# A change to a kernel

A Trainium2 kernel in raw Bass. Each change is traced through the code before it is run; then its result is given, and at the end why.

## The inputs

The reference program's inputs, by name, type and shape:

~~~text
L0_attn_X: float32 [2, 1024, 256]
L0_attn_ln_g: float32 [256]
L0_attn_ln_b: float32 [256]
L0_attn_Wq: float32 [256, 256]
L0_attn_bq: float32 [256]
L0_attn_Wk: float32 [256, 256]
L0_attn_bk: float32 [256]
L0_attn_Wv: float32 [256, 256]
L0_attn_bv: float32 [256]
L0_attn_Wo: float32 [256, 256]
L0_attn_bo: float32 [256]
L0_ffn_U: float32 [8, 256, 64]
L0_ffn_V: float32 [8, 64, 256]
L0_ffn_W1: float32 [256, 256]
L0_ffn_b1: float32 [256]
L0_ffn_W2: float32 [256, 8]
L0_ffn_b2: float32 [8]
~~~

## The kernel

This version passes the check below.

~~~python
from contextlib import ExitStack
import concourse.bass as bass
from concourse import mybir
ALU = mybir.AluOpType
ACT = mybir.ActivationFunctionType
AX = mybir.AxisListType
F32 = mybir.dt.float32
BF16 = mybir.dt.bfloat16
I32 = mybir.dt.int32
P = 128
HEADS = 16
DH = 16
HPG = 4
VW = 32
CHUNK = 512
TPC = CHUNK // P
LN_EPS = 1e-5
MASKED = -1e30
RSQRT_MAGIC = float(0x5F3759DF)
DVE_RING, ACT_RING = 4, 3
STACKS = 4
PROBS = 3
TERMS, PARTS = 6, 3
ROWS = TERMS * DH
RES = 3
def max_units(tiles):
    units = []
    for t in range(tiles):
        for k0 in range(0, (t + 1) * P, CHUNK):
            w = min(CHUNK, (t + 1) * P - k0)
            n = 4 if w == P else 2 if w == 2 * P else 1
            units += [(t, k0, w, tuple(range(j, j + n)), k0 + w == (t + 1) * P) for j in range(0, HPG, n)]
    return units
def block_units(tiles, g, c):
    mine = [u for u, unit in enumerate(max_units(tiles)) if unit[0] // TPC == c]
    if g == c == 0:
        mine.sort(key=lambda u: max_units(tiles)[u][3][-1] >= HPG // 2)
    return mine
def score_steps(tiles):
    return [(c, kt, max(kt * P, c * CHUNK), kt == TPC * (c + 1) - 1)
            for c in range(tiles // TPC) for kt in range(TPC * (c + 1))]
def attention_order(b, groups, tiles, beside):
    chunks = tiles // TPC
    units, steps = max_units(tiles), score_steps(tiles)
    blocks = [(i - c, c) for i in range(groups + chunks - 1) for c in range(chunks) if 0 <= i - c < groups]
    blocks = [(0, 0), (1, 0), (0, 1), (2, 0), (1, 1), (3, 0), (2, 1), (3, 1)]
    todo = [(g, u) for g, c in blocks for u in block_units(tiles, g, c)]
    at = [(g, s) for g, c in blocks for s, step in enumerate(steps) if step[0] == c]
    first_step = [at.index((g, min(s for s, step in enumerate(steps) if step[0] == c))) for g, c in blocks]
    needed = [sum(units[u][0] // TPC == c for u in range(len(units))) for _, c in blocks]
    needed = [sum(needed[:i + 1]) for i in range(len(blocks))]
    course = [(0, needed[0] + 6), (first_step[1], needed[1] + 12), (first_step[2] - 1, needed[2] + 1), (first_step[-1] - 3, needed[-1])]
    order, issued, due = [], 0, []
    def issue_max(upto):
        nonlocal issued
        if issued == len(todo) and due:
            order.append(("rows", b, *due.pop(0)[1:]))
        while issued < min(upto, len(todo)):
            g, u = todo[issued]
            order.append(("max", b, g, u))
            issued += 1
            if issued in needed:
                g, c = blocks[needed.index(issued)]
                order.append(("split", b, g, c))
                due.append((issued + (3 if b or issued > needed[0] else 0), g, c))
            while due and issued >= due[0][0]:
                order.append(("rows", b, *due.pop(0)[1:]))
    def target(k):
        for (k0, n0), (k1, n1) in zip(course, course[1:]):
            if k < k1:
                return n0 + (n1 - n0) * (k - k0) / (k1 - k0)
        return len(todo)
    issue_max(course[0][1])
    opening, order = order, []
    for k in range(len(at) + 3):
        for j in range(HPG):
            if k < len(at):
                if j == 0 and k in first_step:
                    n = first_step.index(k)
                    issue_max(needed[n])
                    while due and blocks.index(due[0][1:]) <= n:
                        order.append(("rows", b, *due.pop(0)[1:]))
                order.append(("score", b, *at[k], j))
            issue_max(int(target(k + (j + 1) / HPG)))
            for behind, when, kind in ((2, 0, "drain"), (3, 1, "turn")):
                if j == when and 0 <= k - behind < len(at) and steps[at[k - behind][1]][3]:
                    order.append((kind, b, at[k - behind][0], steps[at[k - behind][1]][0]))
            more = beside.get(k, [])
            order += more[j * len(more) // HPG:(j + 1) * len(more) // HPG]
        if 0 < k <= len(at):
            order.append(("value", b, *at[k - 1]))
            g, s = at[k - 1]
    return opening, order
def with_parts(order):
    out, pending, age = [], None, 0
    for ev in order:
        if pending and ev[0] == "stack":
            out.append(pending)
            pending = None
        out.append(ev)
        age += 1
        if pending and (ev[0] == "qk" or age > 3):
            out.append(pending)
            pending = None
        if ev[0] == "qk":
            pending, age = ("part", *ev[1:]), 0
    return out
def woven(*lists):
    at = sorted(((i + 0.5) / len(l), n, i) for n, l in enumerate(lists) for i in range(len(l)))
    return [lists[n][i] for _, n, i in at]
def program_order(batches, groups, tiles, parts):
    C = tiles // TPC
    ks, pairs = range(parts), range(0, tiles, 2)
    def chunk_tiles(c):
        return range(c * TPC, (c + 1) * TPC)
    def begin(b, c):
        return ([("xt", b, c, k) for k in ks] + [("qk", b, m, c, w) for m in ks for w in range(2)]
                + [("stack", b, 0, c)])
    def residual(b, c):
        return [("ot", b, c, k) for k in ks] + [
            ("r1", b, t) for t in pairs if t in chunk_tiles(c)] + [("ln2", b, c * TPC, TPC)]
    def mixture(b, c):
        return ([("x1t", b, c, k) for k in ks], [("h", b, c, k) for k in ks] + [("lg", b, c), ("weigh", b, c)])
    def maps(b, c):
        ts = chunk_tiles(c)
        o = [[("vx", b, t)] * (t in ts) + [("avt", b, t - 1)] * (t - 1 in ts) + [("u", b, t - 2)] * (t - 2 in ts)
             for t in range(ts[0], ts[-1] + 3)]
        return [e for part in o for e in part]
    half = len(pairs) // 2
    vs = [[("v", b, t) for t in pairs] for b in range(batches)]
    third = [[("ln3", b, c * TPC, TPC) for c in range(C)] for b in range(batches)]
    order = ([("load", 0)] + [("ln1", 0, c * TPC, TPC) for c in range(C)] + begin(0, 0) + [("stack", 0, 1, 0)]
             + begin(0, 1)[:parts] + vs[0][:2])
    for b in range(batches):
        nb = b + 1
        res = [residual(b, c) for c in range(C)]
        mix = [mixture(b, c) for c in range(C)]
        m = [maps(b, c) for c in range(C)]
        beside = {35: res[0][:parts], 36: res[0][parts:parts + 1], 37: res[0][parts + 1:], 41: mix[0][0], 42: mix[0][1][:parts], 43: mix[0][1][parts:], 44: [("alpha", b, 0)] + m[0][:1], 45: m[0][1:2],
                  46: m[0][2:4], 47: m[0][4:6], 48: m[0][6:7], 49: m[0][7:8], 50: m[0][8:9]}
        if nb < batches:
            beside[30] = [("early", nb)]
            beside[38] = [("ln1", nb, 0, TPC)]
            beside[49] = m[0][7:8] + [("xt", nb, 0, k) for k in ks]
            beside[43] += [("ln1", nb, TPC, TPC)]
        if b == 0:
            beside[9] = [("fold", 0)]
        for k, t in zip((13, 17, 21, 25), pairs):
            beside[k] = [("bo", b, t)]
        for k, g, c in ((2, 2, 0), (4, 1, 1), (11, 3, 0), (15, 2, 1), (22, 3, 1)):
            beside[k] = [("stack", b, g, c)] + beside.get(k, [])
        opening, rest = attention_order(b, groups, tiles, beside)
        qks = begin(b, 1)[parts:]
        if b == 0:
            at_split = opening.index(("split", 0, 0, 0))
            order += qks + woven(opening[:at_split], vs[0][2:3]) + [opening[at_split]] + vs[0][3:] + opening[at_split + 1:]
        else:
            order += qks[:3] + woven(qks[3:-1], before[:5], opening[:5]) + qks[-1:]
            order += woven(before[5:], opening[5:], vs[b][:1]) + third[b - 1][1:] + vs[b][1:]
        order += rest
        turned, mixed = mix[1]
        ot, (r4, r6, n) = res[1][:parts], res[1][parts:]
        if nb < batches:
            first, second = begin(nb, 0), begin(nb, 1)
            before = m[1]
            qk, (here, xt, later) = first[parts:-1], (first[-1:], second[:parts], [("stack", nb, 1, 0)])
            order += qk[:1] + ot + qk[1:2] + m[0][9:10] + [r4, r6, n] + m[0][10:] + qk[2:3] + [("load", nb)]
            order += turned + qk[3:] + here + later + third[b][:1] + xt + mixed + [("alpha", b, 1)]
        else:
            order += ot + [r4, r6, n] + m[0][9:] + turned + mixed
            order += [("alpha", b, 1)] + m[1][:2] + third[b][:1] + m[1][2:-3] + [("ln3", b, TPC, 2)] + m[1][-3:] + [("ln3", b, TPC + 2, 2)]
    return order
def block_kernel(nc, x, vecs, rows, wq, wk, wv, wo, w1, w2, vt, ut, out):
    NB, S, D = x.shape
    T = S // P
    C = S // CHUNK
    KC = D // P
    E = w2.shape[1]
    ER = vt.shape[1]
    RC = ER // P
    G = HEADS // HPG
    units, steps = max_units(T), score_steps(T)
    U, ST = len(units), len(steps)
    order = with_parts(program_order(NB, G, T, KC))
    x_v = x.rearrange("b (t p) d -> b p t d", p=P)
    out_v = out.rearrange("b (t p) d -> b p t d", p=P)
    with ExitStack() as ctx:
        def sb(name, shape, dt=F32):
            return ctx.enter_context(nc.sbuf_tensor(name, shape, dt))
        def sem(name):
            return ctx.enter_context(nc.semaphore(name))
        w_qk = sb("w_qk", [P, KC, 2, D])
        w_v = sb("w_v", [P, KC, D])
        w_o = sb("w_o", [P, KC, D])
        w_1 = sb("w_1", [P, KC, D])
        w_2 = sb("w_2", [P, KC, E])
        v_t = sb("v_t", [P, KC, ER])
        u_t = sb("u_t", [P, RC, D])
        cols = sb("cols", [P, 5, KC])
        flat = sb("flat", [P, 2 * D + E])
        bv = sb("bv", [P, KC])
        ident = sb("ident", [P, P])
        ident_b = sb("ident_b", [P, P], BF16)
        mask = sb("mask", [P, P], BF16)
        minus = sb("minus", [P, 2], BF16)
        x_in = sb("x_in", [P, T, D])
        x1 = sb("x1", [P, T, D])
        qk_raw = sb("qk_raw", [P, 2, C, PARTS * KC * CHUNK // 2])
        res = sb("res", [P, RES, CHUNK])
        va = sb("va", [P, T, HEADS, VW])
        stq = [sb(f"stq{i}", [P, C, HPG, CHUNK], BF16) for i in range(STACKS)]
        stk = [sb(f"stk{i}", [P, C, HPG, CHUNK], BF16) for i in range(STACKS)]
        pr = [sb(f"pr{i}", [P, HPG, CHUNK]) for i in range(PROBS)]
        mx = sb("mx", [P, 2, C, C, HPG, TPC])
        mres = sb("mres", [P, HPG, TPC])
        mhl = sb("mhl", [P, 2, PARTS, HPG, TPC], BF16)
        mrow = sb("mrow", [PARTS * HPG * TPC, 2, P], BF16)
        av_raw = sb("av_raw", [P, 2, CHUNK])
        rs = sb("rs", [P, TPC, HPG])
        st6 = sb("st6", [P, T, 6])
        mv = sb("mv", [P, T, 2])
        nv = sb("nv", [P, 4, TPC])
        rstd = sb("rstd", [P, T])
        lg = sb("lg", [P, C, TPC, E])
        le = sb("le", [P, C, TPC, E])
        sm = sb("sm", [P, C, TPC])
        alpha = sb("alpha", [P, C, TPC, E])
        o_t = h_t = sb("o_t", [P, KC, CHUNK])
        x1_t = sb("x1_t", [P, KC, CHUNK])
        avx = sb("avx", [P, 2, ER])
        avt = sb("avt", [P, 2, ER])
        o_sb = y = x1
        early_x, early_xh = ([qk_raw[:, w, c, 0:TPC * D].rearrange("p (t d) -> p t d", d=D) for c in range(C)] for w in range(2))
        xt = pr[2][:].rearrange("p (c k) s -> p c k s", c=C)
        ps = ctx.enter_context(nc.psum_tensor("ps", [P, 8, CHUNK], F32))
        values_bank = ps[:, DVE_RING + ACT_RING, :]
        s_cols = sem("s_cols")
        s_flat = sem("s_flat")
        s_bv = sem("s_bv")
        s_w = {n: sem(f"s_w_{n}") for n in ("qk", "v", "o", "1", "2", "vt", "ut")}
        s_early = sem("s_early")
        s_x = [sem(f"s_x{i}") for i in range(T // 2)]
        s_ident = sem("s_ident")
        s_mask = sem("s_mask")
        s_one_minus = sem("s_one_minus")
        s_minus = sem("s_minus")
        s_ones = sem("s_ones")
        s_bo = sem("s_bo")
        s_dve = sem("s_dve")
        s_xh = sem("s_xh")
        s_act_full = sem("s_act_full")
        s_act_free = sem("s_act_free")
        s_dve_full = sem("s_dve_full")
        s_dve_free = sem("s_dve_free")
        s_high = sem("s_high")
        s_mid = sem("s_mid")
        s_low = sem("s_low")
        s_stack = [[[sem(f"s_stack{i}_{c}_{h}") for h in range(2)] for c in range(C)] for i in range(STACKS)]
        s_split = sem("s_split")
        s_rows = [sem(f"s_rows{i}") for i in range(2)]
        s_causal = sem("s_causal")
        s_value = sem("s_value")
        s_drain = sem("s_drain")
        s_x1 = sem("s_x1_done")
        s_logits = sem("s_logits")
        s_weighed = sem("s_weighed")
        s_y = sem("s_y")
        s_out = sem("s_out")
        def count(*kinds):
            return {ev: n + 1 for n, ev in enumerate(e for e in order if e[0] in kinds)}
        n_act = count("xt", "v", "score", "ot", "x1t", "h", "avt")
        n_dve = count("qk", "fold", "max", "rows", "turn", "r1", "lg", "vx", "u")
        n_high, n_part = count("qk"), count("part")
        n_ln1, n_ln2, n_ln3, n_weigh = count("ln1"), count("ln2"), count("ln3"), count("weigh")
        n_logits = count("lg")
        n_split, n_rows = count("split"), count("rows")
        n_value, n_drain = count("value"), count("drain")
        on_diagonal = [s for s, (c, kt, q0, _) in enumerate(steps) if q0 == kt * P]
        n_causal = {ev: n + 1 for n, ev in enumerate(e for e in order if e[0] == "value" and e[3] in on_diagonal)}
        LOADS = 16 * 6
        first_unit, first_of_half = set(), {}
        for g in range(G):
            for c in range(C):
                mine = block_units(T, g, c)
                first_unit.add((g, mine[0]))
                for h in range(2):
                    u = next(u for u in mine if any(j // 2 == h for j in units[u][3]))
                    first_of_half.setdefault((g, u), []).append(h)
        def act_bank(ev):
            return ps[:, DVE_RING + (n_act[ev] - 1) % ACT_RING, :]
        def dve_bank(ev):
            return ps[:, (n_dve[ev] - 1) % DVE_RING, :]
        def probs(b, g, s):
            return pr[(n_value["value", b, g, s] - 1) % PROBS]
        def xh(b, c):
            return early_xh[c] if b else pr[0][:, 2 * c:2 * c + 2].rearrange("p h (t d) -> p (h t) d", d=D)
        def stored(b):
            return sum(ev[1] < b for ev in n_ln3)
        def part(w, c, n):
            return parts(w, c)[:, n]
        def parts(w, c):
            return qk_raw[:, w, c].bitcast(BF16).rearrange("p (n m s) -> p n m s", n=PARTS, m=KC)
        def stack_of(b, g):
            return (b * G + g) % STACKS
        def last_step(c):
            return [s for s in range(ST) if steps[s][0] == c][-1]
        def span(c):
            return slice(c * CHUNK, (c + 1) * CHUNK)
        def tile(t):
            return slice(t * P, (t + 1) * P)
        block = ctx.enter_context(nc.Block())
        @block.sync
        def _(sp):
            def weight(dst, src, name):
                sp.dma_start(dst, src.rearrange("(k p) n -> p k n", p=P)).then_inc(s_w[name], 16)
            for ev in order:
                kind, b = ev[:2]
                if kind == "load":
                    for i in range(T // 2):
                        if b and i == 0:
                            sp.wait_ge(s_x1, n_ln2["ln2", b - 1, (C - 1) * TPC, TPC])
                        sp.dma_start(x_in[:, 2 * i:2 * i + 2, :], x_v[b, :, 2 * i:2 * i + 2, :]).then_inc(s_x[i], 16)
                        if b == 0 and i == 1:
                            sp.dma_start(cols[:], vecs.rearrange("p (v k) -> p v k", v=5)).then_inc(s_cols, 16)
                            weight(w_qk[:, :, 0, :], wq, "qk")
                            weight(w_qk[:, :, 1, :], wk, "qk")
                    if b == 0:
                        sp.dma_start(flat[:], rows.partition_broadcast(P)).then_inc(s_flat, 16)
                        weight(w_v[:], wv, "v")
                        for k in range(KC):
                            sp.dma_start(bv[:, k:k + 1], rows[k * P:(k + 1) * P].rearrange("(p o) -> p o", o=1)).then_inc(s_bv, 16)
                if kind == "early":
                    for g in range(G):
                        for c in range(C):
                            for h in range(2):
                                sp.wait_ge(s_stack[g][c][h], LOADS * b)
                    for c in range(C):
                        sp.dma_start(early_x[c], x_v[b, :, c * TPC:(c + 1) * TPC, :]).then_inc(s_early, 16)
                if kind == "stack":
                    _, _, g, c = ev
                    n = b * G + g
                    if n >= STACKS:
                        sp.wait_ge(s_value, n_value["value", *divmod(n - STACKS, G), ST - 1])
                    q, k = stq[stack_of(b, g)], stk[stack_of(b, g)]
                    for i in range(2):
                        head = slice((2 * g + i) * DH, (2 * g + i + 1) * DH)
                        heads = slice(2 * i, 2 * i + 2)
                        q_parts = parts(0, c)[head].rearrange("p n m s -> p n (m s)")
                        k_parts = parts(1, c)[head].rearrange("p n m s -> p n (m s)")
                        made = ((s_high, n_high["qk", b, KC - 1, c, 1]), (s_mid, n_part["part", b, KC - 1, c, 1]),
                                (s_low, n_part["part", b, KC - 1, c, 1]))
                        for part_of_q, row, terms in ((0, 0, 3), (1, 3 * DH, 2), (2, 5 * DH, 1)):
                            sp.wait_ge(*made[part_of_q])
                            q_rows, k_row = slice(row, row + terms * DH), (5 * DH, 3 * DH, 0)[part_of_q]
                            k_rows = slice(k_row, k_row + (part_of_q + 1) * DH)
                            same = q_parts[:, part_of_q:part_of_q + 1].to_broadcast([DH, terms, KC * CHUNK])
                            sp.dma_start(q[q_rows, c, heads], same).then_inc(s_stack[stack_of(b, g)][c][i], 16)
                            sp.dma_start(k[k_rows, c, heads], k_parts[:, 0:part_of_q + 1]).then_inc(s_stack[stack_of(b, g)][c][i], 16)
                    if n == 0 and c == C - 1:
                        weight(w_o[:], wo, "o")
                        weight(w_1[:], w1, "1")
                        weight(w_2[:], w2, "2")
                        weight(v_t[:], vt, "vt")
                        weight(u_t[:], ut, "ut")
                if kind == "rows":
                    _, _, g, c = ev
                    if (b, g, c) != (0, 0, 0):
                        sp.wait_ge(s_dve_free, n_dve[ev])
                        sp.dma_start(stq[stack_of(b, g)][ROWS:ROWS + PARTS, c], mrow[:, c, :]).then_inc(s_rows[c], 16)
                if kind == "ln3":
                    _, _, t, n = ev
                    sp.wait_ge(s_y, n_ln3[ev])
                    sp.dma_start(out_v[b, :, t:t + n, :], y[:, t:t + n, :]).then_inc(s_out, 16)
            sp.wait_ge(s_out, 16 * stored(NB))
        @block.gpsimd
        def _(pool):
            pool.memset(minus[:], -1.0).then_inc(s_one_minus, 1)
            pool.memset(ident[:], 0.0).then_inc(s_ident, 1)
            pool.wait_ge(s_ident, 1)
            pool.affine_select(out=ident[:], in_=ident[:], compare_op=ALU.not_equal, fill=1.0, base=0,
                               pattern=[[-1, P]], channel_multiplier=1).then_inc(s_ident, 1)
            pool.memset(ident_b[:], 0.0).then_inc(s_mask, 1)
            pool.memset(mask[:], 0.0).then_inc(s_mask, 1)
            pool.wait_ge(s_mask, 2)
            pool.affine_select(out=ident_b[:], in_=ident_b[:], compare_op=ALU.not_equal, fill=1.0, base=0,
                               pattern=[[-1, P]], channel_multiplier=1).then_inc(s_mask, 1)
            pool.affine_select(out=mask[:], in_=mask[:], compare_op=ALU.is_ge, fill=MASKED, base=0,
                               pattern=[[-1, P]], channel_multiplier=1).then_inc(s_mask, 1)
            pool.memset(va[:, :, :, DH:], 1.0).then_inc(s_ones, 1)
            for ev in order:
                kind, b = ev[:2]
                if kind == "bo":
                    pool.wait_ge(s_dve_free, n_dve["fold", 0])
                    pool.wait_ge(s_x[ev[2] // 2], 16 * (b + 1))
                    if b == 0 and ev[2] % TPC == 0:
                        pool.wait_ge(s_xh, ev[2] // TPC + 1)
                    for t in range(ev[2], ev[2] + 2):
                        pool.tensor_tensor(x_in[:, t, :], x_in[:, t, :], flat[:, D:2 * D], ALU.add).then_inc(s_bo, 1)
                if kind == "part":
                    _, _, m, c, w = ev
                    pool.wait_ge(s_mid, n_part[ev])
                    pool.tensor_tensor(part(w, c, 2)[:, m], res[:, n_part[ev] % RES], part(w, c, 1)[:, m],
                                       ALU.subtract).then_inc(s_low, 1)
                if kind == "value" and ev in n_causal:
                    _, _, g, s = ev
                    q0 = steps[s][2]
                    blk = probs(b, g, s)[:, :, q0 % CHUNK:q0 % CHUNK + P]
                    pool.wait_ge(s_act_free, n_act["score", b, g, s, HPG - 1])
                    pool.affine_select(out=blk, in_=blk, compare_op=ALU.is_ge, fill=0.0, base=0,
                                       pattern=[[0, HPG], [1, P]], channel_multiplier=-1).then_inc(s_causal, 1)
        @block.scalar
        def _(act):
            act.wait_ge(s_cols, 16)
            nc.scalar.activation(le[:, 0, 0, 0:1], cols[:, 0, 0:1], ACT.Exp)
            act.wait_ge(s_one_minus, 1)
            for i in range(STACKS):
                nc.scalar.activation(stk[i][ROWS:ROWS + PARTS].rearrange("p c h s -> p (c h s)").bitcast(F32),
                                     minus[ROWS:ROWS + PARTS, :].bitcast(F32).to_broadcast([PARTS, C * HPG * CHUNK // 2]),
                                     ACT.Copy).then_inc(s_minus, 1)
            for ev in order:
                kind, b = ev[:2]
                if kind in ("xt", "ot", "x1t", "h"):
                    _, _, c, k = ev
                    act.wait_ge(s_act_full, n_act[ev])
                    if kind == "xt":
                        ins = nc.scalar.activation(xt[:, c, k, :], act_bank(ev), ACT.Identity,
                                                   scale=cols[:, 0, k:k + 1], bias=cols[:, 1, k:k + 1])
                    elif kind == "h":
                        ins = nc.scalar.activation(h_t[:, k, :], act_bank(ev), ACT.Relu, bias=cols[:, 4, k:k + 1])
                    else:
                        ins = nc.scalar.activation((o_t if kind == "ot" else x1_t)[:, k, :], act_bank(ev), ACT.Copy)
                    ins.then_inc(s_act_free, 1)
                if ev == ("rows", 0, 0, 0):
                    act.wait_ge(s_dve_free, n_dve[ev])
                    act.dma_start(stq[0][ROWS:ROWS + PARTS, 0], mrow[:, 0, :]).then_inc(s_rows[0], 16)
                if kind == "v":
                    t = ev[2]
                    act.wait_ge(s_act_full, n_act[ev])
                    nc.scalar.activation(va[:, t:t + 2, :, 0:DH], act_bank(ev).rearrange("p (t h d) -> p t h d", t=2, h=HEADS),
                                         ACT.Copy).then_inc(s_act_free, 1)
                if kind == "qk":
                    _, _, m, c, w = ev
                    act.wait_ge(s_dve_full, n_dve[ev])
                    nc.scalar.activation(part(w, c, 0)[:, m], dve_bank(ev),
                                         ACT.Identity, bias=cols[:, 2 + w, m:m + 1]).then_inc(s_high, 1)
                if kind == "part":
                    _, _, m, c, w = ev
                    act.wait_ge(s_dve_free, n_dve["qk", b, m, c, w])
                    nc.scalar.activation(part(w, c, 1)[:, m], res[:, n_part[ev] % RES], ACT.Copy).then_inc(s_mid, 1)
                if kind == "score":
                    _, _, g, s, j = ev
                    c, kt, q0, _ = steps[s]
                    n = n_value["value", b, g, s]
                    if j == 0 and n > PROBS:
                        act.wait_ge(s_value, n - PROBS)
                    act.wait_ge(s_act_full, n_act[ev])
                    nc.scalar.activation(probs(b, g, s)[:, j, q0 - c * CHUNK:], act_bank(ev)[:, q0 - c * CHUNK:],
                                         ACT.Exp, scale=DH ** -0.5).then_inc(s_act_free, 1)
                if kind == "drain":
                    _, _, g, c = ev
                    act.wait_ge(s_value, n_value["value", b, g, last_step(c)])
                    n = n_drain[ev]
                    if n > 2:
                        before = [e for e in order if e[0] == "drain"][n - 3]
                        act.wait_ge(s_dve_full, n_dve["turn", *before[1:]])
                    nc.scalar.activation(av_raw[:, n % 2, :], values_bank, ACT.Copy).then_inc(s_drain, 1)
                if kind == "weigh":
                    c = ev[2]
                    act.wait_ge(s_logits, n_logits["lg", b, c])
                    nc.scalar.activation(le[:, c], lg[:, c], ACT.Exp).then_inc(s_weighed, 1)
                if kind == "avt":
                    t = ev[2]
                    act.wait_ge(s_act_full, n_act[ev])
                    if t >= 2:
                        act.wait_ge(s_dve_full, n_dve["u", b, t - 2])
                    nc.scalar.activation(avt[:, t % 2, :], act_bank(ev), ACT.Copy).then_inc(s_act_free, 1)
        @block.vector
        def _(dve):
            done = [0]
            def link(ins):
                done[0] += 1
                ins.then_inc(s_dve, 1)
                dve.wait_ge(s_dve, done[0])
            def make_rstd(ts):
                v, i, yy, t = (nv[:, n, :len(ts)] for n in range(4))
                span_ = slice(ts[0], ts[-1] + 1)
                link(nc.vector.tensor_scalar(v, mv[:, span_, 1], LN_EPS, None, ALU.add))
                link(nc.vector.tensor_scalar(i.bitcast(I32), v.bitcast(I32), 1, None, ALU.logical_shift_right))
                link(nc.vector.tensor_scalar(yy.bitcast(I32), i.bitcast(I32), -1.0, RSQRT_MAGIC, ALU.mult, ALU.add))
                for step in range(3):
                    link(nc.vector.tensor_tensor(t, yy, yy, ALU.mult))
                    link(nc.vector.scalar_tensor_tensor(i, t, -0.5, v, ALU.mult, ALU.mult))
                    dst = rstd[:, span_] if step == 2 else yy
                    link(nc.vector.scalar_tensor_tensor(dst, i, 1.5, yy, ALU.add, ALU.mult))
            def layer_norm(ts, dst, src, sem_):
                for t in ts:
                    ins = nc.vector.bn_stats(st6[:, t, :], src[:, t - ts[0], :])
                link(ins)
                for t in ts:
                    ins = nc.vector.bn_aggr(mv[:, t, :], st6[:, t, :])
                link(ins)
                make_rstd(ts)
                for t in ts:
                    ins = nc.vector.tensor_scalar(dst[:, t - ts[0], :], src[:, t - ts[0], :], mv[:, t, 0:1], rstd[:, t:t + 1],
                                                  ALU.subtract, ALU.mult)
                ins.then_inc(sem_, 1)
            for ev in order:
                kind, b = ev[:2]
                if kind == "ln1":
                    _, _, t, n = ev
                    if b == 0:
                        for i in range(t // 2, (t + n) // 2):
                            dve.wait_ge(s_x[i], 16)
                    else:
                        dve.wait_ge(s_early, 16 * C * b)
                    c = t // TPC
                    layer_norm(range(t, t + n), xh(b, c), early_x[c] if b else x_in[:, t:t + n], s_xh)
                if kind == "qk":
                    _, _, m, c, w = ev
                    if n_high[ev] == 1:
                        dve.wait_ge(s_cols, 16)
                        dve.wait_ge(s_flat, 16)
                    dve.wait_ge(s_high, n_high[ev])
                    if n_high[ev] > RES:
                        dve.wait_ge(s_low, n_high[ev] - RES)
                    nc.vector.scalar_tensor_tensor(
                        res[:, n_high[ev] % RES], dve_bank(ev), cols[:, 2 + w, m:m + 1],
                        part(w, c, 0)[:, m], ALU.add, ALU.subtract).then_inc(s_dve_free, 1)
                if kind == "fold":
                    dve.wait_ge(s_flat, 16)
                    dve.wait_ge(s_dve_full, n_dve[ev])
                    nc.vector.tensor_tensor(flat[:, D:2 * D], dve_bank(ev)[:, 0:D], flat[:, D:2 * D], ALU.add).then_inc(s_dve_free, 1)
                if kind == "max":
                    _, _, g, u = ev
                    t, k0, w, heads, _ = units[u]
                    dve.wait_ge(s_dve_full, n_dve[ev])
                    if (g, u) in first_unit and b * G + g >= 2:
                        dve.wait_ge(s_split, n_split["split", *divmod(b * G + g - 2, G), t // TPC])
                    dst = mx[:, g % 2, t // TPC, k0 // CHUNK, heads[0]:heads[-1] + 1, t % TPC]
                    src = dve_bank(ev)[:, 0:len(heads) * w].rearrange("p (h k) -> p h k", k=w)
                    nc.vector.tensor_reduce(dst, src, AX.X, ALU.max).then_inc(s_dve_free, 1)
                    last_max = n_dve[ev]
                if kind == "split":
                    _, _, g, c = ev
                    dve.wait_ge(s_dve_free, last_max)
                    whole = mx[:, g % 2, c, 0]
                    if c:
                        link(nc.vector.tensor_tensor(whole, mx[:, g % 2, c, 0], mx[:, g % 2, c, 1], ALU.max))
                    if b * G + g:
                        dve.wait_ge(s_dve_full, n_dve["rows", *divmod(b * G + g - 1, G), c])
                    link(nc.vector.tensor_copy(mhl[:, c, 0], whole))
                    link(nc.vector.tensor_tensor(mres[:], whole, mhl[:, c, 0], ALU.subtract))
                    link(nc.vector.tensor_copy(mhl[:, c, 1], mres[:]))
                    nc.vector.tensor_tensor(mhl[:, c, 2], mres[:], mhl[:, c, 1], ALU.subtract).then_inc(s_split, 1)
                if kind == "rows":
                    _, _, g, c = ev
                    dve.wait_ge(s_dve_full, n_dve[ev])
                    if b * G + g:
                        dve.wait_ge(s_rows[c], 16 * (b * G + g))
                    nc.vector.tensor_copy(mrow[:, c, :], dve_bank(ev)[0:PARTS * HPG * TPC, 0:P]).then_inc(s_dve_free, 1)
                if kind == "turn":
                    _, _, g, c = ev
                    dve.wait_ge(s_dve_full, n_dve[ev])
                    if b and g == 0 and c == 0:
                        dve.wait_ge(s_out, 16 * stored(b))
                    o4 = dve_bank(ev).rearrange("p (t h v) -> p t h v", t=TPC, h=HPG)
                    link(nc.vector.reciprocal(rs[:], o4[:, :, :, DH]))
                    nc.vector.tensor_tensor(
                        o_sb[:, c * TPC:(c + 1) * TPC, g * HPG * DH:(g + 1) * HPG * DH].rearrange(
                            "p t (h d) -> p t h d", h=HPG),
                        o4[:, :, :, 0:DH], rs[:].unsqueeze(3).to_broadcast([P, TPC, HPG, DH]),
                        ALU.mult).then_inc(s_dve_free, 1)
                if kind == "r1":
                    t = ev[2]
                    dve.wait_ge(s_dve_full, n_dve[ev])
                    dve.wait_ge(s_bo, b * T + t + 2)
                    nc.vector.tensor_tensor(x_in[:, t:t + 2, :], dve_bank(ev).rearrange("p (t d) -> p t d", t=2),
                                            x_in[:, t:t + 2, :], ALU.add).then_inc(s_dve_free, 1)
                    dve.wait_ge(s_dve_free, n_dve[ev])
                if kind == "ln2":
                    layer_norm(range(ev[2], ev[2] + ev[3]), x1[:, ev[2]:ev[2] + ev[3]], x_in[:, ev[2]:ev[2] + ev[3]], s_x1)
                if kind == "lg":
                    c = ev[2]
                    dve.wait_ge(s_dve_full, n_dve[ev])
                    b2 = flat[:, 2 * D:].unsqueeze(1).to_broadcast([P, TPC, E])
                    nc.vector.tensor_tensor(lg[:, c], dve_bank(ev)[:, 0:TPC * E].rearrange("p (t e) -> p t e", t=TPC), b2,
                                            ALU.add).then_inc(s_dve_free, 1)
                    dve.wait_ge(s_dve_free, n_dve[ev])
                    link(nc.vector.tensor_reduce(sm[:, c], lg[:, c], AX.X, ALU.max))
                    nc.vector.tensor_tensor(lg[:, c], lg[:, c], sm[:, c].unsqueeze(2).to_broadcast([P, TPC, E]),
                                            ALU.subtract).then_inc(s_logits, 1)
                if kind == "alpha":
                    c = ev[2]
                    dve.wait_ge(s_weighed, n_weigh["weigh", b, c])
                    link(nc.vector.tensor_reduce(sm[:, c], le[:, c], AX.X, ALU.add))
                    link(nc.vector.reciprocal(sm[:, c], sm[:, c]))
                    link(nc.vector.tensor_tensor(alpha[:, c], le[:, c], sm[:, c].unsqueeze(2).to_broadcast([P, TPC, E]),
                                                 ALU.mult))
                if kind == "vx":
                    t = ev[2]
                    dve.wait_ge(s_dve_full, n_dve[ev])
                    if t >= 2:
                        dve.wait_ge(s_act_full, n_act["avt", b, t - 2])
                    nc.vector.tensor_tensor(
                        avx[:, t % 2, :].rearrange("p (e r) -> p e r", e=E),
                        dve_bank(ev).rearrange("p (e r) -> p e r", e=E),
                        alpha[:, t // TPC, t % TPC, :].unsqueeze(2).to_broadcast([P, E, ER // E]),
                        ALU.mult).then_inc(s_dve_free, 1)
                if kind == "u":
                    t = ev[2]
                    dve.wait_ge(s_dve_full, n_dve[ev])
                    nc.vector.tensor_tensor(x1[:, t, :], dve_bank(ev)[:, 0:D], x1[:, t, :], ALU.add).then_inc(s_dve_free, 1)
                if kind == "ln3":
                    dve.wait_ge(s_dve_free, n_dve["u", b, ev[2] + ev[3] - 1])
                    layer_norm(range(ev[2], ev[2] + ev[3]), y[:, ev[2]:ev[2] + ev[3]], x1[:, ev[2]:ev[2] + ev[3]], s_y)
        @block.tensor
        def _(pe):
            def take_act(ev):
                if n_act[ev] > ACT_RING:
                    pe.wait_ge(s_act_free, n_act[ev] - ACT_RING)
                return act_bank(ev)
            def take_dve(ev):
                if n_dve[ev] > DVE_RING:
                    pe.wait_ge(s_dve_free, n_dve[ev] - DVE_RING)
                return dve_bank(ev)
            def weights(name, b, n=16):
                if b == 0:
                    pe.wait_ge(s_w[name], n)
            def turn(bank, src, k):
                for i in range(TPC):
                    last = nc.tensor.transpose(bank[:, tile(i)], src[:, i, tile(k)], ident[:])
                return last
            def product(out_, lhs, rhs, n):
                for k in range(n):
                    last = nc.tensor.matmul(out_, lhs(k), rhs(k), start=(k == 0), stop=(k == n - 1))
                return last
            def turn_over(n):
                for _ in range(n):
                    nc.tensor.matmul(values_bank, ident_b[:], ident_b[:].unsqueeze(1).to_broadcast([P, TPC, P]),
                                     start=True, stop=True)
            pe.wait_ge(s_mask, 4)
            turn_over(20)
            pe.wait_ge(s_ident, 2)
            for ev in order:
                kind, b = ev[:2]
                if kind in ("xt", "ot", "x1t"):
                    _, _, c, k = ev
                    bank = take_act(ev)
                    if kind == "xt":
                        pe.wait_ge(s_xh, n_ln1["ln1", b, c * TPC, TPC])
                        src = xh(b, c)
                    if kind == "ot":
                        pe.wait_ge(s_dve_free, n_dve["turn", b, G - 1, c])
                        src = o_sb[:, c * TPC:(c + 1) * TPC]
                    if kind == "x1t":
                        pe.wait_ge(s_x1, n_ln2["ln2", b, c * TPC, TPC])
                        src = x1[:, c * TPC:(c + 1) * TPC]
                    turn(bank, src, k).then_inc(s_act_full, 1)
                    if ev == ("xt", 0, 0, KC - 1):
                        turn_over(5)
                if kind == "qk":
                    _, _, m, c, w = ev
                    bank = take_dve(ev)
                    weights("qk", b, 32)
                    pe.wait_ge(s_act_free, n_act["xt", b, c, KC - 1])
                    product(bank, lambda k: w_qk[:, k, w, tile(m)], lambda k: xt[:, c, k, :], KC).then_inc(s_dve_full, 1)
                if kind == "fold":
                    bank = take_dve(ev)
                    weights("o", b)
                    pe.wait_ge(s_bv, 16 * KC)
                    product(bank[:, 0:D], lambda k: bv[:, k:k + 1].to_broadcast([P, P]), lambda k: w_o[:, k, :], KC).then_inc(s_dve_full, 1)
                if kind == "v":
                    t = ev[2]
                    bank = take_act(ev)
                    weights("v", b)
                    for i in range(2):
                        c, n = divmod(t + i, TPC)
                        last = product(bank[:, i * D:(i + 1) * D], lambda k: xt[:, c, k, tile(n)], lambda k: w_v[:, k, :], KC)
                    last.then_inc(s_act_full, 1)
                if kind == "max":
                    _, _, g, u = ev
                    t, k0, w, heads, diagonal = units[u]
                    q, k = stq[stack_of(b, g)], stk[stack_of(b, g)]
                    for h in first_of_half.get((g, u), []):
                        pe.wait_ge(s_stack[stack_of(b, g)][t // TPC][h], LOADS * ((b * G + g) // STACKS + 1))
                    if b == 0 and g == 0:
                        pe.wait_ge(s_mask, 4)
                    bank = take_dve(ev)
                    for i, j in enumerate(heads):
                        last = nc.tensor.matmul(bank[:, i * w:(i + 1) * w], q[0:ROWS, t // TPC, j, tile(t % TPC)],
                                                k[0:ROWS, k0 // CHUNK, j, 0:w], start=True, stop=not diagonal)
                        if diagonal:
                            last = nc.tensor.matmul(bank[:, (i + 1) * w - P:(i + 1) * w], ident_b[:], mask[:],
                                                    start=False, stop=True)
                    last.then_inc(s_dve_full, 1)
                if kind == "rows":
                    _, _, g, c = ev
                    pe.wait_ge(s_split, n_split["split", b, g, c])
                    nc.tensor.matmul(take_dve(ev)[0:PARTS * HPG * TPC, 0:P], mhl[:, c].rearrange("p a h t -> p (a h t)"),
                                     ident_b[:], start=True, stop=True).then_inc(s_dve_full, 1)
                if kind == "score":
                    _, _, g, s, j = ev
                    c, kt, q0, _ = steps[s]
                    if kt == 0 and j == 0:
                        if b == g == c == 0:
                            pe.wait_ge(s_minus, STACKS)
                        pe.wait_ge(s_rows[c], 16 * (b * G + g + 1))
                    bank = take_act(ev)
                    nc.tensor.matmul(bank[:, q0 - c * CHUNK:], stk[stack_of(b, g)][0:ROWS + PARTS, kt // TPC, j, tile(kt % TPC)],
                                     stq[stack_of(b, g)][0:ROWS + PARTS, c, j, q0 - c * CHUNK:],
                                     start=True, stop=True).then_inc(s_act_full, 1)
                if kind == "value":
                    _, _, g, s = ev
                    c, kt, q0, ends = steps[s]
                    if ev in n_causal:
                        pe.wait_ge(s_causal, n_causal[ev])
                    else:
                        pe.wait_ge(s_act_free, n_act["score", b, g, s, HPG - 1])
                    if n_value[ev] == 1:
                        pe.wait_ge(s_ones, 1)
                    if g == 0:
                        pe.wait_ge(s_act_free, n_act["v", b, kt // 2 * 2])
                    if kt == 0:
                        if n_drain["drain", b, g, c] > 1:
                            pe.wait_ge(s_drain, n_drain["drain", b, g, c] - 1)
                    for j in range(HPG):
                        last = nc.tensor.matmul(values_bank[j * VW:(j + 1) * VW, q0 - c * CHUNK:],
                                                va[:, kt, g * HPG + j, :], probs(b, g, s)[:, j, q0 - c * CHUNK:],
                                                start=(kt == 0), stop=ends)
                    last.then_inc(s_value, 1)
                if kind == "turn":
                    _, _, g, c = ev
                    n = n_drain["drain", b, g, c]
                    pe.wait_ge(s_drain, n)
                    bank = take_dve(ev)
                    for i in range(TPC):
                        last = nc.tensor.transpose(bank[:, tile(i)], av_raw[:, n % 2, tile(i)], ident[:])
                    last.then_inc(s_dve_full, 1)
                if kind == "r1":
                    t = ev[2]
                    bank = take_dve(ev)
                    weights("o", b)
                    pe.wait_ge(s_act_free, n_act["ot", b, t // TPC, KC - 1])
                    for i in range(2):
                        last = product(bank[:, i * D:(i + 1) * D], lambda k: o_t[:, k, tile((t + i) % TPC)], lambda k: w_o[:, k, :], KC)
                    last.then_inc(s_dve_full, 1)
                if kind == "h":
                    _, _, c, m = ev
                    bank = take_act(ev)
                    weights("1", b)
                    pe.wait_ge(s_act_free, n_act["x1t", b, c, KC - 1])
                    product(bank, lambda k: w_1[:, k, tile(m)], lambda k: x1_t[:, k, :], KC).then_inc(s_act_full, 1)
                if kind == "lg":
                    c = ev[2]
                    bank = take_dve(ev)
                    weights("2", b)
                    pe.wait_ge(s_act_free, n_act["h", b, c, KC - 1])
                    for i in range(TPC):
                        last = product(bank[:, i * E:(i + 1) * E], lambda k: h_t[:, k, tile(i)],
                                       lambda k: w_2[:, k, :], KC)
                    last.then_inc(s_dve_full, 1)
                if kind == "vx":
                    t = ev[2]
                    bank = take_dve(ev)
                    weights("vt", b)
                    product(bank, lambda k: x1_t[:, k, tile(t % TPC)], lambda k: v_t[:, k, :], KC).then_inc(s_dve_full, 1)
                if kind == "avt":
                    t = ev[2]
                    bank = take_act(ev)
                    pe.wait_ge(s_dve_free, n_dve["vx", b, t])
                    for r in range(RC):
                        last = nc.tensor.transpose(bank[:, tile(r)], avx[:, t % 2, tile(r)], ident[:])
                    last.then_inc(s_act_full, 1)
                if kind == "u":
                    t = ev[2]
                    bank = take_dve(ev)
                    weights("ut", b)
                    pe.wait_ge(s_act_free, n_act["avt", b, t])
                    product(bank[:, 0:D], lambda k: avt[:, t % 2, tile(k)], lambda k: u_t[:, k, :], RC).then_inc(s_dve_full, 1)
def kernel(**inputs):
    import numpy as np
    import concourse.bacc as bacc
    from concourse.bass_utils import run_bass_kernel_spmd
    a = {k: np.asarray(v) for k, v in inputs.items()}
    x = a["L0_attn_X"]
    D = x.shape[-1]
    n = D // P
    def by_pairs(v):
        return v.reshape(-1, HEADS // HPG, 2, n, DH).transpose(0, 3, 1, 2, 4).reshape(v.shape)
    def by_partition(v):
        return v.reshape(n, P).T
    vecs = np.concatenate([by_partition(v) for v in (
        a["L0_attn_ln_g"], a["L0_attn_ln_b"], by_pairs(a["L0_attn_bq"]), by_pairs(a["L0_attn_bk"]), a["L0_ffn_b1"])], axis=1)
    rows = np.concatenate([a["L0_attn_bv"], a["L0_attn_bo"], a["L0_ffn_b2"]])
    ins = {
        "x": x, "vecs": vecs, "rows": rows,
        "wq": by_pairs(a["L0_attn_Wq"]), "wk": by_pairs(a["L0_attn_Wk"]), "wv": a["L0_attn_Wv"], "wo": a["L0_attn_Wo"],
        "w1": a["L0_ffn_W1"], "w2": a["L0_ffn_W2"],
        "vt": a["L0_ffn_V"].transpose(2, 0, 1).reshape(D, -1),
        "ut": a["L0_ffn_U"].transpose(0, 2, 1).reshape(-1, D),
    }
    nc = bacc.Bacc("TRN2", target_bir_lowering=False, num_devices=1)
    arrays, args = {}, []
    for name, v in ins.items():
        v = np.ascontiguousarray(v)
        arrays[f"in_{name}"] = v
        args.append(nc.dram_tensor(f"in_{name}", v.shape, mybir.dt.from_np(v.dtype), kind="ExternalInput").ap())
    out = nc.dram_tensor("out_y", x.shape, mybir.dt.from_np(x.dtype), kind="ExternalOutput").ap()
    block_kernel(nc, *args, out)
    r = run_bass_kernel_spmd(nc, [arrays], core_ids=[0])
    return r.results[0]["out_y"]
~~~

## The check

Each version is built for the chip and then run in the instruction-level simulator with its race detector on. The run must end, and the outputs must be finite and agree with the reference within bounds. A version can fail by a data race, a semaphore race, a deadlock, NaN or inf, wrong values, a read of memory that it has not written, or a refusal by the build. The simulator fills memory that was never written with NaN and refuses most reads of bytes that still belong to an earlier tile.

## Change 1, to the kernel above

~~~diff
--- before.py
+++ after.py
@@ -16,6 +16,7 @@
 TPC = CHUNK // P
 LN_EPS = 1e-5
 MASKED = -1e30
+FLT_MAX = 3.4028235e38
 RSQRT_MAGIC = float(0x5F3759DF)
 DVE_RING, ACT_RING = 4, 3
 STACKS = 4
@@ -31,6 +32,8 @@
             n = 4 if w == P else 2 if w == 2 * P else 1
             units += [(t, k0, w, tuple(range(j, j + n)), k0 + w == (t + 1) * P) for j in range(0, HPG, n)]
     return units
+def on_vector(unit):
+    return unit[4] and len(unit[3]) == 1
 def block_units(tiles, g, c):
     mine = [u for u, unit in enumerate(max_units(tiles)) if unit[0] // TPC == c]
     if g == c == 0:
@@ -212,6 +215,7 @@
         stk = [sb(f"stk{i}", [P, C, HPG, CHUNK], BF16) for i in range(STACKS)]
         pr = [sb(f"pr{i}", [P, HPG, CHUNK]) for i in range(PROBS)]
         mx = sb("mx", [P, 2, C, C, HPG, TPC])
+        causal = sb("causal", [P, CHUNK])
         mres = sb("mres", [P, HPG, TPC])
         mhl = sb("mhl", [P, 2, PARTS, HPG, TPC], BF16)
         mrow = sb("mrow", [PARTS * HPG * TPC, 2, P], BF16)
@@ -386,6 +390,10 @@
                                pattern=[[-1, P]], channel_multiplier=1).then_inc(s_mask, 1)
             pool.affine_select(out=mask[:], in_=mask[:], compare_op=ALU.is_ge, fill=MASKED, base=0,
                                pattern=[[-1, P]], channel_multiplier=1).then_inc(s_mask, 1)
+            pool.memset(causal[:], 0.0).then_inc(s_mask, 1)
+            pool.wait_ge(s_mask, 5)
+            pool.affine_select(out=causal[:, CHUNK - P:], in_=causal[:, CHUNK - P:], compare_op=ALU.is_ge, fill=MASKED, base=0,
+                               pattern=[[-1, P]], channel_multiplier=1).then_inc(s_mask, 1)
             pool.memset(va[:, :, :, DH:], 1.0).then_inc(s_ones, 1)
             for ev in order:
                 kind, b = ev[:2]
@@ -481,6 +489,7 @@
                 done[0] += 1
                 ins.then_inc(s_dve, 1)
                 dve.wait_ge(s_dve, done[0])
+            dve.wait_ge(s_mask, 6)
             def make_rstd(ts):
                 v, i, yy, t = (nv[:, n, :len(ts)] for n in range(4))
                 span_ = slice(ts[0], ts[-1] + 1)
@@ -537,8 +546,12 @@
                     if (g, u) in first_unit and b * G + g >= 2:
                         dve.wait_ge(s_split, n_split["split", *divmod(b * G + g - 2, G), t // TPC])
                     dst = mx[:, g % 2, t // TPC, k0 // CHUNK, heads[0]:heads[-1] + 1, t % TPC]
-                    src = dve_bank(ev)[:, 0:len(heads) * w].rearrange("p (h k) -> p h k", k=w)
-                    nc.vector.tensor_reduce(dst, src, AX.X, ALU.max).then_inc(s_dve_free, 1)
+                    if on_vector(units[u]):
+                        nc.vector.tensor_tensor_reduce(dve_bank(ev)[:, 0:w], dve_bank(ev)[:, 0:w], causal[:, CHUNK - w:], 1.0, -FLT_MAX,
+                                                       ALU.add, ALU.max, dst).then_inc(s_dve_free, 1)
+                    else:
+                        src = dve_bank(ev)[:, 0:len(heads) * w].rearrange("p (h k) -> p h k", k=w)
+                        nc.vector.tensor_reduce(dst, src, AX.X, ALU.max).then_inc(s_dve_free, 1)
                     last_max = n_dve[ev]
                 if kind == "split":
                     _, _, g, c = ev
@@ -688,8 +701,8 @@
                     bank = take_dve(ev)
                     for i, j in enumerate(heads):
                         last = nc.tensor.matmul(bank[:, i * w:(i + 1) * w], q[0:ROWS, t // TPC, j, tile(t % TPC)],
-                                                k[0:ROWS, k0 // CHUNK, j, 0:w], start=True, stop=not diagonal)
-                        if diagonal:
+                                                k[0:ROWS, k0 // CHUNK, j, 0:w], start=True, stop=not diagonal or on_vector(units[u]))
+                        if diagonal and not on_vector(units[u]):
                             last = nc.tensor.matmul(bank[:, (i + 1) * w - P:(i + 1) * w], ident_b[:], mask[:],
                                                     start=False, stop=True)
                     last.then_inc(s_dve_full, 1)
~~~

### Trace

1. The hunks, in order.
- `FLT_MAX = 3.4028235e38`: a new constant.
- `on_vector(unit)`: true for a diagonal unit with one head.
- `causal = sb("causal", [P, CHUNK])`: fp32, 512*4 = 2048 bytes per partition.
- GpSimd: `memset(causal)` takes `s_mask` to 5, a wait for 5 follows, and an `affine_select` on the last 128 columns takes it to 6.
- Vector: `dve.wait_ge(s_mask, 6)` before any work.
- Vector `max`: for `on_vector` units, `tensor_tensor_reduce` reads the PSUM bank and `causal`, writes the bank in place and writes the reduced value to `mx`.
- TensorE `max`: those units get no mask matmul, and their first matmul has `stop=True`.

2. Which units change? The shapes imply KC = 2, D = 256, T = 8, C = 2. In `max_units`, t=0 gives w=128, n=4; t=1 gives w=256, n=2; t=2 gives w=384, n=1, diagonal; t=3 gives w=512, n=1, diagonal. For t=4 there are four non-diagonal units of w=512 and a diagonal one of w=128 with four heads. t=6 has non-diagonal 512 units and diagonal 384 units; t=7 has non-diagonal 512 units and diagonal 512 units. So `on_vector` selects w in {384, 512} only. Both engines call the same function on the same `units[u]`, so the mask is added exactly once per diagonal unit.

3. Does the mask line up? For w=384, `causal[:, CHUNK - w:]` is columns 128..511, 384 wide; its last 128 columns are the triangle at 384..511. For w=512 it is columns 0..511. The old matmul added the mask to `bank[:, (i+1)*w-P:(i+1)*w]`, which with i=0 is columns w-128..w-1: the same place. The `affine_select` keeps 0 where p - i >= 0 and fills -1e30 elsewhere, with the same pattern as `mask`. The masks agree up to bf16 rounding of -1e30, which no maximum picks, because the diagonal key is always unmasked.

4. Arithmetic of the new instruction: (bank + causal) * 1.0, reduced with max from -FLT_MAX. Could the constant overflow fp32? The fp32 maximum is about 3.40282347e38; the literal exceeds it by about 3.4e30, while half a spacing there is about 1e31, so it rounds to the finite maximum. Real scores replace the seed. The argument order (scale, scalar, op0, op1, accumulator) cannot be confirmed from a printed signature; the values 1.0, -FLT_MAX, add, max, `dst` fit that order. The Trainium skill does not say.

5. Operand legality. `in0` is PSUM fp32 and `in1` is SBUF fp32. In the Trainium skill, "PSUM — Partial Sum Buffer" allows a VectorE instruction at most one tensor input from PSUM and requires 4-byte writes there; one PSUM input and an fp32 output satisfy both. `dst` is `mx[:, g%2, c, k0//CHUNK, j:j+1, t%TPC]`, shape [P, 1]: one value per partition, as an accumulator output needs. Both data inputs have shape [P, w]. The output covers exactly the input's addresses at the same step, so no element is overwritten before it is read by a shifted access.

6. Is the in-place PSUM write ordered with TensorE? Take n_dve = m on bank (m-1)%4. The vector engine waits `s_dve_full` >= m, issued with the last matmul into that bank. TensorE reuses the bank at m+4, after `s_dve_free` >= m, and the increment hangs on the new instruction itself. The reuse of this bank therefore comes after both the bank write and the accumulator write. The four banks differ, so a neighbouring reduction on bank m%4 touches nothing of this one. No other reader of a `max` bank exists: ScalarE reads vector banks only for `qk` events.

7. Are stale written-bits a danger? The vector write leaves them alone. Every next user of a vector bank (`qk`, `rows`, `max`, `lg` and others) begins with `start=True` or is a transpose, so the altered scores are overwritten. The removed second matmul took no wait with it; `last` is now the single score matmul and still carries `s_dve_full`.

8. `mx` order. The first unit of a block waits for the split two groups earlier, and that line stays above both branches. The split waits `s_dve_free` >= `last_max`, set after both branches. For block (0,0), the sorted list puts the units with only heads 0-1 first and the others afterwards; each (head, tile) slot is still written once, by either branch. For c=1 the k0=0 units fill chunk 0 and the diagonal units fill chunk 1, both complete before `last_max` on the in-order vector queue. No slot that the split reads is left unwritten.

9. `s_mask` counts. Memsets of `ident_b` and `mask`: 1, 2. Wait 2. Two selects: 3, 4. `causal` memset: 5. Wait 5, select: 6. Could TensorE's wait for 4 be met with the `mask` select unfinished and the `causal` memset counted instead? The Trainium skill's "GPSIMD Engine Reference" has each core start N+1 only after finishing its share of N, with completion needing all eight cores, so the memset cannot complete ahead of the select. Increments 1 to 6 arrive in order and 4 has one meaning. The same page warns that a cross-core read needs a wait; the in-place select has `pool.wait_ge(s_mask, 5)`, covering the memset.

10. Is `causal` visible to its reader? `dve.wait_ge(s_mask, 6)` stands in the vector program before the event loop, so every read follows the final select. Nothing writes `causal` later. Deadlock? GpSimd reaches increment 6 after waiting only on its own `s_mask` counts; it needs nothing from the vector engine by then. The late start merely delays `ln1`.

11. Space, in bytes per partition. Weights `w_qk` to `w_o`, `w_1`, `v_t`, `u_t`: 18432. Constants about 3124. `x_in` and `x1`: 16384. `qk_raw` 24576, `res` 6144, `va` 16384, stacks 65536, `pr` 24576. `mx` to `mrow` 1280, `av_raw` 4096, small statistics 448, and `o_t`, `x1_t`, `avx`, `avt` 16384. Total 197364, plus 108*E for the E-sized arrays (864 at E=8), plus 2048 for `causal`: about 200276. Against about 208 KiB, over 11 KiB remain.

12. Neighbours on the vector queue. A `tensor_reduce` after a `tensor_tensor_reduce` uses a different bank and `mx` slot, and each accumulator is seeded afresh by -FLT_MAX. The new instruction has one SBUF tensor input, so the different-quadrant hang cannot apply.

13. Weighing. No fault followed from any step. The riskiest new access is the vector write back into the PSUM bank, closed by `pe.wait_ge(s_dve_free, n_dve[ev] - DVE_RING)` with the increment on that same instruction; the `causal` read is closed by `dve.wait_ge(s_mask, 6)`. What remains uncertain is the builder's signature and its acceptance of the fused reduce. The forecast is that the version should pass.

Verdict before the run: it passes the check (chance of passing: 85 in 100).

### Result

The version passed the check. It also gave the right result on a Trainium2 chip.

## Why change 1 passed

A near version failed with a data race:

~~~text
RaceCondition: Single-core race (core 0)
WRITE(masked) without proper synchronization with prior op WRITE(masked) which is DVE instruction #58, but this WRITE is only synchronized with DVE instructions through #55.
Prior Instruction I-1868 : DVE TENSOR_TENSOR_REDUCE_ADD_MAX wait:S[s_dve_full]>=10 out=[dt.float32@masked_set:[[512, 128], [1, 384]], dt.float32@mx_set+2:[[128, 128], [4, 1]]] in=[dt.float32@ps_set+512:[[4096, 128], [1, 384]], dt.float32@causal_set+128:[[512, 128], [1, 384]], -340282350000000000000000000000000000000, 1] isa_opcode=174 verify=True op_name=TENSOR_TENSOR_REDUCE_ADD_MAX rd1_en=True subdim=0 shape=CustomDveShape.TTSS imm2=0.0 row=1 perf_max=0 stateful=False 
[cut]
~~~

From that version to this one:

~~~diff
--- before.py
+++ after.py
@@ -216,5 +216,4 @@
         pr = [sb(f"pr{i}", [P, HPG, CHUNK]) for i in range(PROBS)]
         mx = sb("mx", [P, 2, C, C, HPG, TPC])
-        masked = sb("masked", [P, CHUNK])
         causal = sb("causal", [P, CHUNK])
         mres = sb("mres", [P, HPG, TPC])
@@ -549,5 +548,5 @@
                     dst = mx[:, g % 2, t // TPC, k0 // CHUNK, heads[0]:heads[-1] + 1, t % TPC]
                     if on_vector(units[u]):
-                        nc.vector.tensor_tensor_reduce(masked[:, 0:w], dve_bank(ev)[:, 0:w], causal[:, CHUNK - w:], 1.0, -FLT_MAX,
+                        nc.vector.tensor_tensor_reduce(dve_bank(ev)[:, 0:w], dve_bank(ev)[:, 0:w], causal[:, CHUNK - w:], 1.0, -FLT_MAX,
                                                        ALU.add, ALU.max, dst).then_inc(s_dve_free, 1)
                     else:
~~~

The easiest place to break is the elementwise output of `tensor_tensor_reduce`, which nobody needs but which must be written somewhere. Here it goes into `dve_bank(ev)`, and `pe.wait_ge(s_dve_free, n_dve[ev] - DVE_RING)` guards each reuse. Event 10 uses bank (10-1)%4 = 1. Event 14 is the next on that bank: its matmul waits for `s_dve_free` >= 10, and the vector engine waits for `s_dve_full` >= 14. Two vector writes to one bank are therefore ordered through TensorE.

The near version wrote every such output to the single buffer `masked`. Its message shows the prior write as `wait:S[s_dve_full]>=10`, DVE instruction #58, while the later write is synchronized only through #55. The later instruction is cut off. Likely it is event 11: its matmul waited for `s_dve_free` >= 7, three events before 10, which matches 58 - 55 = 3 at one vector instruction per event. The ring orders an event with the one four back, not with its neighbour. Event 11 in place writes bank 2.

The rule comes from the message: a write after a write on the vector queue needs synchronization, and queue order alone does not count. The code supplies it for the banks.

The trace in hindsight. The forecast was right. Step 6 decided it: "TensorE reuses the bank at m+4, after `s_dve_free` >= m", with the increment on the instruction that writes.

Step 10 is false in "waiting only on its own `s_mask` counts": before increment 6 the GpSimd program also has `pool.wait_ge(s_ident, 1)`, met by its own memset, so there is still no deadlock.

Step 4 left the argument order of `tensor_tensor_reduce` as an unseen signature. The pass settles it and the builder's acceptance; the near message's `TENSOR_TENSOR_REDUCE_ADD_MAX` also shows add, then max. The chip run settles the PSUM write back for this kernel. The byte total of step 11 recounts to 200276 with E = 8.

To carry over. When a fused vector instruction gains an output that nobody reads, check what orders two successive writes of it: a single scratch buffer needs a wait or an explicit drain unless other waits already order the two writes, while a ring bank already passed through another engine's wait may be ordered by that chain.
